# A change to a kernel

A Trainium2 kernel in raw Bass. Each change is traced through the code before it is run; then its result is given, and at the end why.

## The inputs

From the reference program:

~~~python
kernel_name = 'mk_lm_tower_d2_tok_ids512_r4_9b88ed'
~~~

The reference program's inputs, by name, type and shape:

~~~text
x: int32 [4, 512]
L0_tok_token_emb: float32 [128, 128]
L0_tok_time_lin_w: float32 [64]
L0_tok_time_lin_b: float32 [64]
L0_tok_time_w: float32 [64]
L0_tok_time_b: float32 [64]
L0_tok_vel_w1: float32 [64]
L0_tok_vel_b1: float32 [64]
L0_tok_vel_w2: float32 [128, 64]
L0_tok_vel_b2: float32 [128]
L0_tok_vel_ln_g: float32 [128]
L0_tok_vel_ln_b: float32 [128]
L0_tok_dur_lin_w: float32 [64]
L0_tok_dur_lin_b: float32 [64]
L0_tok_dur_w: float32 [64]
L0_tok_dur_b: float32 [64]
L0_attn_Wq: float32 [1024, 128]
L0_attn_Wk: float32 [1024, 128]
L0_attn_Wv: float32 [1024, 128]
L0_attn_Wu: float32 [128, 1024]
L0_ffn_gfc1_w: float32 [128, 128]
L0_ffn_gfc1_b: float32 [128]
L0_ffn_gfc2_w: float32 [8, 128]
L0_ffn_gfc2_b: float32 [8]
L0_ffn_W1: float32 [512, 128]
L0_ffn_b1: float32 [512]
L0_ffn_W2: float32 [128, 512]
L0_ffn_b2: float32 [128]
L0_ffn_ln_g: float32 [128]
L0_ffn_ln_b: float32 [128]
L0_ffn_tv_W1: float32 [8, 512, 128]
L0_ffn_tv_b1: float32 [8, 512]
L0_ffn_tv_W2: float32 [8, 128, 512]
L0_ffn_tv_b2: float32 [8, 128]
L0_ffn_tv_ln_g: float32 [8, 128]
L0_ffn_tv_ln_b: float32 [8, 128]
L1_attn_w_q: float32 [128, 512]
L1_attn_w_k: float32 [128, 512]
L1_attn_w_v: float32 [128, 512]
L1_attn_w_out: float32 [512, 128]
L1_attn_b_out: float32 [128]
L1_ffn_w1: float32 [64, 128, 256]
L1_ffn_b1: float32 [64, 256]
L1_ffn_w2: float32 [64, 256, 128]
L1_ffn_b2: float32 [64, 128]
L1_ffn_router_w: float32 [128, 64]
L1_ffn_router_b: float32 [64]
~~~

## The kernel

This version passes the check below. Parts that the changes do not touch are left out, as marked.

~~~python
import math
import concourse.bass as bass
from concourse import mybir
from contextlib import ExitStack
F32 = mybir.dt.float32
F32R = mybir.dt.float32r
BF16 = mybir.dt.bfloat16
I32 = mybir.dt.int32
ALU = mybir.AluOpType
ACT = mybir.ActivationFunctionType
AX = mybir.AxisListType
B, S, D = 4, 512, 128
T = B * S
NC = T // 512
H = 8
DH1 = 64
F0 = 512
E0 = 8
E, HF, TOPK = 64, 256, 42
DROP = E - TOPK
PADS = -DROP % 8
VC = 6
LN_EPS = 1e-5
LAG = 3
PW = 256
P0 = 4 * F0 // 2 + 5
C_ID, C_ONES, C_MASK = 0, 128, 256
C_IDX, C_POS, C_POW, C_INC, C_VN, C_TN = 384, 390, 392, 424, 456, 496
C_ALL = 498
R_LW, R_LB, R_W, R_B, R_B2, R_G, R_BETA, R_ALL = 0, 128, 256, 384, 512, 640, 768, 896
K_VW1, K_VB1, K_GB1, K_LNG, K_LNB, K_TVG, K_TVB, K_BOUT, K_ALL = 0, 1, 2, 3, 4, 5, 13, 21, 22
def vocabulary_tower(nc, tok, consts, rows, cols, emb, vel_w2t, a0, gfc1t, gfc2t, gfc2b, ffn, a1, rw, rb, ew, eb2,
                     comb_dram, out):
    ctx = ExitStack()
    with ctx:
        def sb(name, shape, dt):
            return ctx.enter_context(nc.sbuf_tensor(name, shape, dt))
        def sem(name):
            return ctx.enter_context(nc.semaphore(name))
        HT = sb("residual", [128, T], F32)
        XN = sb("normed", [128, T], F32)
        XHI = sb("normed_hi", [128, T], F32R)
        XLO = sb("normed_lo", [128, T], F32R)
        CS = sb("constants", [128, C_ALL], F32)
        RW_ = sb("row_params", [128, R_ALL], F32)
        CP = sb("col_params", [128, K_ALL], F32)
        V2T = sb("vel_w2t", [64, 128], F32)
        IDB = sb("ident_bf16", [128, 128], BF16)
        MKB = sb("mask_bf16", [128, 128], BF16)
        FA = sb("arena_f32", [128, 21568], F32)
        RA = sb("arena_f32r", [128, 17408], F32R)
        SM = sb("small", [128, 256], F32)
        def fa(at, n):
            return FA[:, at:at + n]
        def ra(at, n):
            return RA[:, at:at + n]
# ... lines 57 to 59 left out
        SQ = [fa(512 * i, 512) for i in range(NC)]
        TOKI = fa(2048, 2048).bitcast(I32)
        DIST = fa(2048, 2048)
        TOKF = fa(4096, 2048)
        TAB = fa(19501, 768)
        PH = fa(20269, 384)
        KQ = fa(20653, 384)
        VE = fa(21037, 128)
        VH = fa(21165, 40)
        VSQ = fa(21205, 128)
        THI, TLO = ra(0, 768), ra(768, 768)
        OH = [ra(at, 2048) for at in (11264, 13312, 11264, 13312, 9216, 15360)]
        PB = [fa(2048 + 2048 * i, 2048).rearrange("p (i t) -> p i t", i=4) for i in range(2)]
        WL = fa(6144, 4096).rearrange("p (w c) -> p w c", w=4)
        XTM = ra(0, 4096)
        MN = ra(4096, 4096)
        XTB = ra(8192, 1024)
        QHI = [ra(11264 + 1024 * i, 512) for i in range(2)]
        QLO = [ra(11776 + 1024 * i, 512) for i in range(2)]
        PTHI = [ra(13312 + 1024 * i, 512) for i in range(2)]
        PTLO = [ra(13824 + 1024 * i, 512) for i in range(2)]
        OHI = [ra(15360 + 1024 * i, 512) for i in range(2)]
        OLO = [ra(15872 + 1024 * i, 512) for i in range(2)]
        NMAX = SM[:, 0:8]
        DEN = SM[:, 8:16]
        RDEN = SM[:, 16:24]
        TV = fa(10240, 9 * P0).rearrange("p (e c) -> p e c", e=9)
        WM = [fa(2048 + P0 * i, P0) for i in range(2)]
# ... lines 88 to 91 left out
        GMB = fa(20669, 128)
        G1HI, G1LO = ra(0, 128), ra(128, 128)
        WSP = [ra(11264 + 2048 * i, 2048) for i in range(2)]
        H1HI = [ra(at, 512) for at in (15360, 16384, 1024, 2048)]
        H1LO = [ra(at, 512) for at in (15872, 16896, 1536, 2560)]
        UP = [0, 1, 6, 7]
        DG = [fa(7172 + 1024 * i, 1024) for i in range(2)]
        GS = SM[:, 24:28]
        G = SM[:, 32:64].rearrange("p (b e) -> p b e", b=B)
        LNG, LNB = SM[:, 64:65], SM[:, 65:66]
        WRAW = [fa(6144 + 514 * i, 514) for i in range(2)]
        HG = [fa(2048 + 1024 * i, 1024) for i in range(4)]
        CB = [fa(10240 + 2048 * i, 2048) for i in range(2)]
        CT = FA[0:E, 14336:14336 + T]
        LG = fa(16384, 1024).rearrange("p (c e) -> p c e", c=16)
        PR = fa(17408, 1024).rearrange("p (c e) -> p c e", c=16)
        CW = fa(18432, 1024).rearrange("p (c e) -> p c e", c=16)
        KP = fa(19456, 1024).rearrange("p (c e) -> p c e", c=16)
        LW = fa(20480, 16 * (E + PADS)).rearrange("p (c e) -> p c e", c=16)
        RWT = fa(9220, E)
        RBT = fa(9284, E)
        EB2 = FA[0:E, 9348:9348 + 128]
        HHI = [ra(1024 * i, 1024) for i in range(2)]
        HLO = [ra(2048 + 1024 * i, 1024) for i in range(2)]
        WHI = [ra(4096 + 1024 * i, 512) for i in range(2)]
        WLO = [ra(4608 + 1024 * i, 512) for i in range(2)]
        V8 = [SM[:, 184 + 8 * j:192 + 8 * j] for j in range(4)]
        RS16 = SM[:, 80:96]
        MX16 = SM[:, 96:112]
        RP16 = SM[:, 112:128]
        NRP16 = SM[:, 216:232]
        D16 = SM[:, 128:144]
        EPS = SM[:, 144:145]
        ONE = CS[:, C_POW:C_POW + 1]
        TN = CS[:, C_TN:C_TN + 2]
        O1, O2, SEM_, SEMC = SM[:, 148:149], SM[:, 149:150], SM[:, 150:151], SM[:, 151:152]
        VM, VV, VS, VR = SM[:, 152:153], SM[:, 153:154], SM[:, 154:155], SM[:, 155:156]
        RSTD = SM[:, 168:184]
        TVS, T16 = SM[:, 156:158], SM[:, 232:248]
        PS = ctx.enter_context(nc.psum_tensor("banks", [128, 8 * 512], F32))
        def bank(i, n=1):
            return PS[:, 512 * i:512 * (i + n)]
        ld = {k: sem("ld_" + k) for k in ("tok", "const", "rows", "a0", "a1", "ffn", "moe")}
        dve_seq = sem("dve_seq")
        names = """tokens onehot onehot_sq onehot_late onehot_used tab_phase tab_sin vel_gelu vel_e vel_sq vel_std emb_tab emb_mm emb_out
            bf_ready eps_ready
            ln_mean ln_xc ln_sq ln_var ln_std ln_rstd ln_bc ln_out ln_src x_hi x_lo
            xt_mm xt_hi xt_lo mn_mm mn_hi mn_lo
            rden p_pool zero_banks xtb_hi xtb_lo q_mm q_hi q_lo s_mm nmax exp p_done pt_mm pt_hi pt_lo av o_hi o_lo y_mm y_add
            gate_w gate_mm gate_sum gate_bc gate_g gates diag mod_pe mod w_hi w_lo h1_mm h1_act h1_lo y0_mm res0 ln_gain offset
            ffn_out logit_mm router dist inv_sum pair comb comb_t comb_s comb_bc comb_b comb_out
            wsplit h_mm gelu scaled hh hl down final out_done""".split()
        s = {k: sem(k) for k in names}
        wld = [sem(f"ld_expert{i}") for i in range(2)]
        cbd = [sem(f"ld_comb{i}") for i in range(2)]
        block = ctx.enter_context(nc.Block())
        def three(pe, o, w_hi, w_lo, x_hi, x_lo, start, stop, **kw):
            pe.matmul(o, w_hi, x_hi, start=start, stop=False, **kw)
            pe.matmul(o, w_hi, x_lo, start=False, stop=False, **kw)
            return pe.matmul(o, w_lo, x_hi, start=False, stop=stop, **kw)
        def bchunk(t, c):
            return t[:, 512 * c:512 * (c + 1)]
        ORDER = [[3, 2, 1, 0], [0, 1, 2, 3]]
        SBANK = [0, 1, 2, 5]
        def seen(layer, c):
            return 128 * (c + 1) if layer == 0 else 512
        def first_query(layer, j):
            return 128 * j if layer == 0 else 0
        def pair_bank(layer, h):
            return bank((4 if layer == 0 else 0) + h // 2)[:, 256 * (h % 2):256 * (h % 2) + 256]
        @block.sync
        def _(sp):
            sp.dma_start(TOKI, tok.partition_broadcast(128)).then_inc(ld["tok"], 16)
            sp.dma_start(CS[:, :], consts).then_inc(ld["const"], 16)
            sp.dma_start(CP[:, :], cols).then_inc(ld["rows"], 16)
            sp.dma_start(RW_[:, :], rows.partition_broadcast(128)).then_inc(ld["rows"], 16)
            sp.dma_start(TAB[:, 0:128], emb).then_inc(ld["rows"], 16)
            sp.dma_start(V2T[:, :], vel_w2t).then_inc(ld["rows"], 16)
            sp.dma_start(WL, a0).then_inc(ld["a0"], 16)
            sp.dma_start(TV, ffn.rearrange("e p c -> p e c")).then_inc(ld["ffn"], 16)
            sp.wait_ge(s["emb_out"], 4)
            sp.dma_start(GF1, gfc1t).then_inc(ld["ffn"], 16)
            sp.dma_start(GF2, gfc2t).then_inc(ld["ffn"], 16)
            sp.dma_start(GF2B, gfc2b.partition_broadcast(128)).then_inc(ld["ffn"], 16)
            sp.wait_ge(s["mn_lo"], H)
            sp.wait_ge(s["mn_hi"], H)
            sp.dma_start(WL[0:DH1], a1).then_inc(ld["a1"], 16)
            sp.wait_ge(s["mn_lo"], 2 * H)
            sp.wait_ge(s["mn_hi"], 2 * H)
            sp.dma_start(RWT, rw).then_inc(ld["moe"], 16)
            sp.dma_start(RBT, rb.partition_broadcast(128)).then_inc(ld["moe"], 16)
            sp.dma_start(EB2, eb2).then_inc(ld["moe"], 16)
            def weights(e, i):
                sp.dma_start(WRAW[i], ew[bass.ds(e, 1), :, :].rearrange("o p c -> (o p) c")).then_inc(wld[i], 16)
            def shares(e, i):
                sp.dma_start(CB[i], comb_dram[bass.ds(e, 1), :].rearrange("o t -> (o t)").partition_broadcast(128))\
                    .then_inc(cbd[i], 16)
            weights(0, 0)
            weights(1, 1)
            sp.wait_ge(s["comb_s"], 4)
            sp.dma_start(comb_dram, CT).then_inc(s["comb_out"], 16)
            sp.wait_ge(s["comb_out"], 16)
            shares(1, 1)
            def expert(e, i):
                sp.wait_ge(s["gelu"], 4 * (e - 1))
                weights(e, i)
                sp.wait_ge(s["scaled"], 4 * (e - 1))
                shares(e, i)
            with sp.Fori(1, E // 2) as pair:
                expert(2 * pair, 0)
                expert(2 * pair + 1, 1)
            sp.wait_ge(s["final"], NC)
            sp.dma_start(out, HT[:, :]).then_inc(s["out_done"], 16)
            sp.wait_ge(s["out_done"], 16)
        @block.gpsimd
        def _(pool):
            def split_x(n):
                for c in range(NC):
                    pool.wait_ge(s["x_hi"], NC * n + c + 1)
                    nc.gpsimd.tensor_tensor(bchunk(XLO, c), bchunk(XN, c), bchunk(XHI, c).bitcast(F32), ALU.subtract)\
                        .then_inc(s["x_lo"], 1)
            def attention(layer):
                w = [seen(layer, c) for c in ORDER[layer]]
                with pool.Fori(0, B) as b:
                    for h in range(H):
                        for c in range(3):
                            i = h % 2
                            pool.wait_ge(s["rden"], 4 * (H * B * layer + H * b + h) + c + 1)
                            nc.gpsimd.tensor_tensor(PB[i][:, c, 0:w[c]], PB[i][:, c, 0:w[c]],
                                                    RDEN[:, 4 * i + c:4 * i + c + 1].to_broadcast([128, w[c]]),
                                                    ALU.mult).then_inc(s["p_pool"], 1)
            def zero_heads():
                nc.gpsimd.memset(XTB.bitcast(F32), 0.0)
                nc.gpsimd.memset(OHI[0].bitcast(F32), 0.0).then_inc(s["o_hi"], 1)
                nc.gpsimd.memset(PB[1][:, 0:3, :], 0.0).then_inc(s["p_pool"], 3)
                nc.gpsimd.memset(PB[1][:, 3, :], 0.0).then_inc(s["p_done"], 1)
            pool.wait_ge(s["emb_mm"], NC)
            zero_heads()
            split_x(0)
            attention(0)
            split_x(1)
            pool.wait_ge(s["ln_gain"], 2)
            for c in range(NC):
                nc.gpsimd.tensor_tensor(bchunk(HT, c), bchunk(HT, c), LNB.to_broadcast([128, 512]), ALU.add)\
                    .then_inc(s["offset"], 1)
            for m in range(4 * B):
                pool.wait_ge(s["h1_act"], m + 1)
                nc.gpsimd.tensor_tensor(H1LO[m % 4], H1F[m % 4], H1HI[m % 4].bitcast(F32), ALU.subtract)\
                    .then_inc(s["h1_lo"], 1)
            pool.wait_ge(s["res0"], B)
            zero_heads()
            split_x(2)
            for c in range(NC):
                nc.gpsimd.tensor_tensor(bchunk(HT, c), bchunk(HT, c),
                                        CP[:, K_BOUT:K_BOUT + 1].to_broadcast([128, 512]), ALU.add)\
                    .then_inc(s["offset"], 1)
            attention(1)
            split_x(3)
            def split_weights(e, i):
                pool.wait_ge(wld[i], 8 * (e - i) + 16)
                nc.gpsimd.tensor_tensor(WHI[i], WRAW[i][:, 0:512], ONE.to_broadcast([128, 512]), ALU.mult)\
                    .then_inc(s["pair"], 1)
                pool.wait_ge(s["pair"], e + 1)
                nc.gpsimd.tensor_tensor(WLO[i], WRAW[i][:, 0:512], WHI[i].bitcast(F32), ALU.subtract)\
                    .then_inc(s["wsplit"], 1)
            for e in range(2):
                split_weights(e, e)
            with pool.Fori(1, E // 2) as pair:
                for i in range(2):
                    pool.wait_ge(s["down"], 4 * (2 * pair + i) - 4)
                    split_weights(2 * pair + i, i)
        @block.scalar
        def _(act):
            A = nc.scalar.activation
            def head_matrices(layer):
                scale = 1 / math.sqrt(D) if layer == 0 else 1 / math.sqrt(DH1)
                for h in range(0, H, 2):
                    act.wait_ge(s["mn_mm"], H * layer + h + 2)
                    for g in (h, h + 1):
                        m = pair_bank(layer, g)
                        A(MN[:, 512 * g:512 * g + 128], m[:, 0:128], ACT.Copy, scale=scale)
                        A(MN[:, 512 * g + 256:512 * g + 384], m[:, 128:256], ACT.Copy).then_inc(s["mn_hi"], 1)
            act.wait_ge(ld["tok"], 16)
            A(TOKF, TOKI, ACT.Relu).then_inc(s["tokens"], 1)
            act.wait_ge(ld["rows"], 64)
            act.wait_ge(ld["const"], 16)
            A(VH[0:64], CS[0:64, C_VN:C_VN + 40], ACT.Gelu, bias=CP[0:64, K_VB1:K_VB1 + 1],
              scale=CP[0:64, K_VW1:K_VW1 + 1]).then_inc(s["vel_gelu"], 1)
            def onehot(k):
                if k > 4:
                    act.wait_ge(s["onehot_late"], k - 4)
                A(DIST, TOKF, ACT.Square, bias=CS[:, C_IDX + k:C_IDX + k + 1], scale=-1.0).then_inc(s["onehot_sq"], 1)
                act.wait_ge(s["onehot_sq"], k - 3)
                A(OH[k], DIST, ACT.Relu, bias=ONE, scale=-1.0).then_inc(s["onehot_late"], 1)
            act.wait_ge(s["tokens"], 1)
            onehot(4)
# ... lines 288 to 296 left out
            for c in range(NC):
                act.wait_ge(s["emb_mm"], c + 1)
                A(bchunk(HT, c), bank(c), ACT.Copy).then_inc(s["emb_out"], 1)
            def norm(n, split=None):
                def square(c):
                    act.wait_ge(s["ln_xc"], NC * n + c + 1)
                    A(SQ[c], bchunk(XN, c), ACT.Square).then_inc(s["ln_sq"], 1)
                def root(c):
                    act.wait_ge(s["ln_var"], NC * n + c + 1)
                    A(RSTD[:, 4 * c:4 * c + 4], bank(4 + c)[:, 0:4], ACT.Sqrt, bias=EPS)\
                        .then_inc(s["ln_std"], 1)
# ... lines 308 to 311 left out
                root(NC - 1)
                if split is not None:
                    for c in range(NC):
                        act.wait_ge(s["ln_out"], NC * n + c + 1)
                        A(bchunk(XHI, c), bchunk(XN, c), ACT.Copy).then_inc(s["x_hi"], 1)
            def tokens_out(layer):
                for c in range(NC):
                    act.wait_ge(s["xt_mm"], NC * layer + c + 1)
                    A(XTM[:, 1024 * c:1024 * c + 512], bank(4 + c), ACT.Copy).then_inc(s["xt_hi"], 1)
            def attention(layer):
                w = [seen(layer, c) for c in ORDER[layer]]
                lo = [first_query(layer, j) for j in ORDER[layer]]
                def query(n, i):
                    act.wait_ge(s["q_mm"], n)
                    A(QHI[i], bank(0), ACT.Copy).then_inc(s["q_hi"], 1)
                query((H * B + 1) * layer + 1, 0)
                tokens_out(layer)
                def step(b, h, first, second):
                    i, v = h % 2, H * b + h
                    one, two = H * B * layer + v, (H * B + 1) * layer + v
                    def part(j):
                        act.wait_ge(s["pt_mm"], 4 * two + j + 1)
                        if j >= 2:
                            act.wait_ge(s["av"], 4 * two + j - 1)
                        A(PTHI[j % 2][:, lo[j]:512], bank(3 + j % 2)[:, lo[j]:512], ACT.Copy).then_inc(s["pt_hi"], 1)
                    def exps(c):
                        act.wait_ge(s["nmax"], 4 * one + c + 1)
                        A(PB[i][:, c, 0:w[c]], bank(SBANK[c])[:, 0:w[c]], ACT.Exp, bias=NMAX[:, 4 * i + c:4 * i + c + 1],
                          accum_out=DEN[:, 4 * i + c:4 * i + c + 1]).then_inc(s["exp"], 1)
                    if second:
                        part(0)
                        part(1)
                    if first:
                        exps(0)
                        exps(1)
                    if second:
                        part(2)
                    if first:
                        exps(2)
                    if second:
                        part(3)
                    if first:
                        query(two + 2, 1 - i)
                    if first:
                        exps(3)
                    if second:
                        act.wait_ge(s["av"], 4 * two + 4)
                        A(OHI[1 - i], bank(6), ACT.Copy).then_inc(s["o_hi"], 1)
                    if first and h == 0:
                        A(XTB[:, 0:512], XTM.bitcast(F32)[:, bass.ds(1024 * b, 512)], ACT.Copy).then_inc(s["xtb_hi"], 1)
                A(SM[:, 146:147], EPS, ACT.Exp)
                with act.Fori(0, B) as b:
                    for h in range(H):
                        step(b, h, True, True)
                step(B, 0, False, True)
                step(B, 1, False, False)
# ... lines 368 to 377 left out
            def diagonals(b):
                act.wait_ge(s["gates"], b + 1)
                for e in range(E0):
                    ins = A(DG[b % 2][:, 128 * e:128 * (e + 1)], ident, ACT.Identity, scale=G[:, b, e:e + 1])
                ins.then_inc(s["diag"], 1)
# ... lines 383 to 417 left out
            def hi_part(m, k):
                act.wait_ge(s["scaled"], m + 1)
                if not isinstance(m, int) or m >= 2:
                    act.wait_ge(s["down"], m - 1)
                A(HHI[k % 2], HG[k % 4], ACT.Copy).then_inc(s["hh"], 1)
            for k in range(4):
                act.wait_ge(s["h_mm"], k + 1)
                A(HG[k % 4], bank(4 + 2 * (k % 2), 2), ACT.Gelu, bias=WRAW[0][:, 512 + k // 2:513 + k // 2])\
                    .then_inc(s["gelu"], 1)
            for c in range(NC):
                act.wait_ge(s["comb_t"], c + 1)
# ... lines 429 to 434 left out
            def expert(e, i):
                for k in range(4):
                    m = 4 * e + k
                    act.wait_ge(s["h_mm"], m + 1)
                    act.wait_ge(s["hl"], m - 3)
                    g = A(HG[k % 4], bank(4 + 2 * (k % 2), 2), ACT.Gelu, bias=WRAW[i][:, 512 + k // 2:513 + k // 2])
                    g.then_inc(s["gelu"], 1)
                    hi_part(m - 1, k + 3)
            expert(1, 1)
            with act.Fori(1, E // 2) as pair:
                expert(2 * pair, 0)
                expert(2 * pair + 1, 1)
            hi_part(4 * E - 1, 3)
        @block.vector
        def _(dve):
            V = nc.vector
            seq = [0]
            def link(ins):
                seq[0] += 1
                ins.then_inc(dve_seq, 1)
                dve.wait_ge(dve_seq, seq[0])
            def head_matrices(layer):
                scale = 1 / math.sqrt(D) if layer == 0 else 1 / math.sqrt(DH1)
                for h in range(0, H, 2):
                    dve.wait_ge(s["mn_hi"], H * layer + h + 2)
                    for g in (h, h + 1):
                        m = pair_bank(layer, g)
                        V.scalar_tensor_tensor(MN[:, 512 * g + 128:512 * g + 256], m[:, 0:128], scale,
                                               MN[:, 512 * g:512 * g + 128].bitcast(F32), ALU.mult, ALU.subtract)
                        V.tensor_tensor(MN[:, 512 * g + 384:512 * g + 512], m[:, 128:256],
                                        MN[:, 512 * g + 256:512 * g + 384].bitcast(F32), ALU.subtract)\
                            .then_inc(s["mn_lo"], 1)
            V.memset(EPS, LN_EPS).then_inc(s["eps_ready"], 1)
# ... lines 468 to 470 left out
            def onehot(k):
                if k >= 2:
                    dve.wait_ge(s["onehot_used"], k - 1)
                V.tensor_scalar(OH[k], TOKF, CS[:, C_IDX + k:C_IDX + k + 1], None, ALU.is_equal)\
                    .then_inc(s["onehot"], 1)
# ... lines 476 to 481 left out
            for kind in range(2):
                for j in range(2):
                    o = 64 * kind
                    V.scalar_tensor_tensor(tab[:, 1 + 2 * kind + j, 0:64], RW_[:, R_LW + o:R_LW + o + 64], TN[:, j:j + 1],
                                           RW_[:, R_LB + o:R_LB + o + 64], ALU.mult, ALU.add)
                    V.scalar_tensor_tensor(PH[:, 128 * kind + 64 * j:128 * kind + 64 * j + 64],
                                           RW_[:, R_W + o:R_W + o + 64], TN[:, j:j + 1],
                                           RW_[:, R_B + o:R_B + o + 64], ALU.mult, ALU.add)
            p0 = pos[:, 0:1]
            link(V.tensor_scalar(O1, p0, 12.0, None, ALU.is_ge))
            link(V.scalar_tensor_tensor(O2, p0, 24.0, O1, ALU.is_ge, ALU.add))
            link(V.scalar_tensor_tensor(SEM_, O2, -12.0, p0, ALU.mult, ALU.add))
            link(V.tensor_scalar(SEMC, SEM_, math.pi / 6.0, None, ALU.mult))
            pn = PH[:, 256:384].rearrange("p (i a b) -> p i a b", a=2, b=2)
            kn = KQ[:, 256:384].rearrange("p (i a b) -> p i a b", a=2, b=2)
            for b_ in range(2):
                V.tensor_scalar(pn[:, :, 0, b_], CS[:, C_POW:C_POW + 32], O2, None, ALU.mult)
                last = V.tensor_scalar(pn[:, :, 1, b_], CS[:, C_INC:C_INC + 32], SEMC, None, ALU.mult)
            link(last)
            link(V.tensor_scalar(KQ, PH, 1 / (2 * math.pi), None, ALU.mult))
# ... lines 502 to 511 left out
            link(V.reduce_sum(VM[0:40], ve, AX.X))
            link(V.tensor_scalar(VM[0:40], VM[0:40], 1.0 / D, None, ALU.mult))
            link(V.tensor_scalar(ve, ve, VM[0:40], None, ALU.subtract))
            link(V.tensor_tensor(VSQ[0:40], ve, ve, ALU.mult))
            link(V.reduce_sum(VR[0:40], VSQ[0:40], AX.X))
            V.tensor_scalar(VV[0:40], VR[0:40], 1.0 / D, None, ALU.mult).then_inc(s["vel_sq"], 1)
            dve.wait_ge(s["vel_std"], 1)
            link(V.reciprocal(VS[0:40], VS[0:40]))
            link(V.tensor_scalar(ve, ve, VS[0:40], None, ALU.mult))
            link(V.tensor_tensor(ve, ve, RW_[0:40, R_G:R_G + 128], ALU.mult))
            dve.wait_ge(s["tab_sin"], 2)
            link(V.tensor_tensor(tab[32:40, 5, :], ve[32:40], RW_[32:40, R_BETA:R_BETA + 128], ALU.add))
            link(V.tensor_copy(THI, TAB))
            V.tensor_tensor(TLO, TAB, THI.bitcast(F32), ALU.subtract).then_inc(s["emb_tab"], 1)
            onehot(2)
            onehot(3)
            head_matrices(0)
            def norm(n, src, gain=None):
                def center(c):
                    dve.wait_ge(s["ln_mean"], NC * n + c + 1)
                    V.tensor_tensor(bchunk(XN, c), bchunk(src, c), bank(c), ALU.subtract).then_inc(s["ln_xc"], 1)
                def invert(c):
                    dve.wait_ge(s["ln_std"], NC * n + c + 1)
                    V.reciprocal(RSTD[:, 4 * c:4 * c + 4], RSTD[:, 4 * c:4 * c + 4]).then_inc(s["ln_rstd"], 1)
                def scale(c):
                    dve.wait_ge(s["ln_bc"], NC * n + c + 1)
                    if gain is None:
                        ins = V.tensor_tensor(bchunk(XN, c), bchunk(XN, c), bank(c), ALU.mult)
                    else:
                        ins = V.scalar_tensor_tensor(bchunk(XN, c), bchunk(XN, c), gain, bank(c), ALU.mult, ALU.mult)
                    ins.then_inc(s["ln_out"], 1)
                for c in range(NC):
# ... lines 544 to 549 left out
            def tokens_out(layer):
                for c in range(NC):
                    dve.wait_ge(s["xt_hi"], NC * layer + c + 1)
                    V.tensor_tensor(XTM[:, 1024 * c + 512:1024 * (c + 1)], bank(4 + c),
                                    XTM[:, 1024 * c:1024 * c + 512].bitcast(F32), ALU.subtract).then_inc(s["xt_lo"], 1)
            def attention(layer):
                w = [seen(layer, c) for c in ORDER[layer]]
                lo = [first_query(layer, j) for j in ORDER[layer]]
                def query(n, i):
                    dve.wait_ge(s["q_hi"], n)
                    V.tensor_tensor(QLO[i], bank(0), QHI[i].bitcast(F32), ALU.subtract).then_inc(s["q_lo"], 1)
                query((H * B + 1) * layer + 1, 0)
                tokens_out(layer)
                dve.wait_ge(s["zero_banks"], layer + 1)
                def step(b, h, first, second):
                    i, v = h % 2, H * b + h
                    one, two = H * B * layer + v, (H * B + 1) * layer + v
                    def part(j):
                        dve.wait_ge(s["pt_hi"], 4 * two + j + 1)
                        V.tensor_tensor(PTLO[j % 2][:, lo[j]:512], bank(3 + j % 2)[:, lo[j]:512],
                                        PTHI[j % 2][:, lo[j]:512].bitcast(F32), ALU.subtract).then_inc(s["pt_lo"], 1)
                    def top(c):
                        dve.wait_ge(s["s_mm"], 4 * one + c + 1)
                        V.tensor_reduce(NMAX[:, 4 * i + c:4 * i + c + 1], bank(SBANK[c])[:, 0:w[c]], AX.X, ALU.max,
                                        negate=True).then_inc(s["nmax"], 1)
                    def over(c):
                        col = slice(4 * i + c, 4 * i + c + 1)
                        dve.wait_ge(s["exp"], 4 * one + c + 1)
                        V.reciprocal(RDEN[:, col], DEN[:, col]).then_inc(s["rden"], 1)
                    dve.wait_ge(s["o_hi"], (H * B + 2) * layer + v + 1)
                    V.tensor_tensor(OLO[i], bank(6), OHI[i].bitcast(F32), ALU.subtract).then_inc(s["o_lo"], 1)
                    if first:
                        top(0)
# ... lines 583 to 586 left out
                    if h == 1:
                        at = bass.ds(512 * ((b + B - 1) % B), 512) if not isinstance(b, int) else slice(1536, 2048)
                        dve.wait_ge(s["y_mm"], (B + 1) * layer + b + 1)
                        if layer == 1:
                            dve.wait_ge(s["offset"], 2 * NC)
                        V.tensor_tensor(HT[:, at], bank(7), HT[:, at], ALU.add).then_inc(s["y_add"], 1)
                    if first:
                        over(0)
# ... lines 595 to 602 left out
                    if first:
# ... lines 604 to 607 left out
                        V.tensor_scalar(PB[i][:, 3, 0:w[3]], PB[i][:, 3, 0:w[3]], RDEN[:, 4 * i + 3:4 * i + 4], None,
                                        ALU.mult).then_inc(s["p_done"], 1)
                    if first and h == 0:
                        dve.wait_ge(s["av"], 4 * two + 4)
# ... lines 612 to 617 left out
                step(B, 1, False, False)
            norm(0, HT)
            attention(0)
            norm(1, HT)
            head_matrices(1)
            for k, (col, base, o) in enumerate(((K_TVG, K_LNG, LNG), (K_TVB, K_LNB, LNB))):
                T8 = T16[:, 8 * k:8 * k + 8]
                link(V.tensor_scalar(T8, CP[:, col:col + E0], CP[:, base:base + 1], None, ALU.subtract))
                link(V.reduce_sum(TVS[:, k:k + 1], T8, AX.X))
                V.scalar_tensor_tensor(o, TVS[:, k:k + 1], 0.03, CP[:, base:base + 1], ALU.mult, ALU.add)\
                    .then_inc(s["ln_gain"], 1)
            dve.wait_ge(s["gate_w"], 1)
            V.tensor_tensor(G1LO, GF1, G1HI.bitcast(F32), ALU.subtract).then_inc(s["gate_w"], 1)
            def gates(b):
                dve.wait_ge(s["gate_sum"], b + 1)
                if b:
                    dve.wait_ge(s["gate_g"], b)
                V.tensor_scalar(GMB, GS[:, b:b + 1].to_broadcast([128, 128]), 1.0 / S, None, ALU.mult)\
                    .then_inc(s["gate_bc"], 1)
                dve.wait_ge(s["gate_g"], b + 1)
                V.tensor_tensor(G[:, b, :], bank(0)[:, 8 * b:8 * b + 8], GF2B, ALU.add).then_inc(s["gates"], 1)
            def modulate(b):
                if b >= 2:
                    dve.wait_ge(s["res0"], b - 1)
                    dve.wait_ge(s["h1_act"], 4 * (b - 1))
                dve.wait_ge(s["gates"], b + 1)
                w = WM[b % 2][:, PW:P0]
                for e in range(E0):
                    ins = V.scalar_tensor_tensor(w, TV[:, 1 + e, PW:P0], G[:, b, e:e + 1],
                                                 TV[:, 0, PW:P0] if e == 0 else w, ALU.mult, ALU.add)
                    if e < E0 - 1:
                        link(ins)
                ins.then_inc(s["mod"], 1)
            def finish(b):
                dve.wait_ge(s["y0_mm"], 4 * (b + 1))
                V.scalar_tensor_tensor(bchunk(XN, b), bank(2 + b % 2), WM[b % 2][:, 1028:1029], bchunk(XN, b),
                                       ALU.add, ALU.add).then_inc(s["res0"], 1)
            gates(0)
            for b in range(B):
# ... lines 657 to 661 left out
                V.tensor_tensor(WSP[b % 2][:, 1024:1024 + PW], bank(4 + b % 2)[:, 0:PW], WSP[b % 2][:, 0:PW].bitcast(F32),
                                ALU.subtract)
                V.tensor_tensor(WSP[b % 2][:, 1024 + PW:2048], WM[b % 2][:, PW:1024],
                                WSP[b % 2][:, PW:1024].bitcast(F32), ALU.subtract).then_inc(s["w_lo"], 1)
                if b >= 1:
                    finish(b - 1)
            finish(B - 1)
            norm(2, XN, LNG)
            for c in range(NC):
                dve.wait_ge(s["ln_out"], NC * 2 + c + 1)
                dve.wait_ge(s["offset"], c + 1)
                ins = V.tensor_tensor(bchunk(HT, c), bchunk(HT, c), bchunk(XN, c), ALU.add)
                ins.then_inc(s["ffn_out"], 1)
            norm(3, HT)
            attention(1)
            norm(4, HT)
            dve.wait_ge(s["logit_mm"], 1)
            dve.wait_ge(ld["moe"], 48)
            def over(x):
                return x.unsqueeze(2).to_broadcast([128, 16, E])
            V.memset(LW[:, :, E:E + PADS], 1e30)
            link(V.tensor_tensor(LG, bank(4, 2).rearrange("p (c e) -> p c e", c=16),
                                 RBT.unsqueeze(1).to_broadcast([128, 16, E]), ALU.add))
            link(V.tensor_reduce(MX16, LG, AX.X, ALU.max))
            link(V.tensor_tensor(LG, LG, over(MX16), ALU.subtract))
            V.tensor_scalar(LG, LG, -87.33654, None, ALU.max).then_inc(s["router"], 1)
            dve.wait_ge(s["router"], 1)
            link(V.tensor_scalar(LW[:, :, 0:E], LG, -1.0, None, ALU.mult))
            free = [0]
            def drop(q):
# ... lines 692 to 703 left out
            def share(q):
                cw, col = CW[:, 4 * q:4 * q + 4, :], slice(4 * q, 4 * q + 4)
                dve.wait_ge(dve_seq, seq[0])
                dve.wait_ge(s["dist"], q + 2)
                link(V.scalar_tensor_tensor(cw, LW[:, 4 * q:4 * q + 4, 0:E], 0.0, cw, ALU.is_ge, ALU.mult))
                link(V.reduce_sum(D16[:, col], cw, AX.X))
                link(V.reciprocal(D16[:, col], D16[:, col]))
                V.tensor_tensor(cw, cw, D16[:, col].unsqueeze(2).to_broadcast([128, 4, E]), ALU.mult)\
                    .then_inc(s["comb"], 1)
            drop(0)
            drop(1)
            dve.wait_ge(s["dist"], 1)
            link(V.reciprocal(RP16, RS16))
            V.tensor_scalar(NRP16, RP16, -1.0, None, ALU.mult).then_inc(s["inv_sum"], 1)
            drop(2)
            share(0)
# ... lines 720 to 722 left out
            share(3)
            def lo_part(m, k):
                dve.wait_ge(s["hh"], m + 1)
                V.tensor_tensor(HLO[k % 2], HG[k % 4], HHI[k % 2].bitcast(F32), ALU.subtract).then_inc(s["hl"], 1)
            def weigh(m, k, i):
                dve.wait_ge(s["gelu"], m + 1)
                V.tensor_tensor(HG[k % 4], HG[k % 4], CB[i][:, 1024 * (k % 2):1024 * (k % 2) + 1024], ALU.mult)\
                    .then_inc(s["scaled"], 1)
            def expert(e, i, first=False):
                for k in range(4):
                    m = 4 * e + k
                    if first and k == 0:
                        dve.wait_ge(s["comb_b"], NC)
                    elif k == 0:
                        dve.wait_ge(cbd[i], 8 * (e + i))
                    weigh(m, k, i)
                    if not (first and k == 0):
                        lo_part(m - 1, k + 3)
            expert(0, 0, True)
            expert(1, 1)
            with dve.Fori(1, E // 2) as pair:
                expert(2 * pair, 0)
                expert(2 * pair + 1, 1)
            lo_part(4 * E - 1, 3)
            dve.wait_ge(s["down"], 4 * E)
            for c in range(NC):
                V.tensor_tensor(bchunk(HT, c), bchunk(HT, c), bank(c), ALU.add).then_inc(s["final"], 1)
        @block.tensor
        def _(pe):
            def head_matrices(layer):
                k = 128 if layer == 0 else DH1
                pe.wait_ge(ld["a0" if layer == 0 else "a1"], 16)
                if layer == 1:
                    pe.wait_ge(s["ln_out"], 2 * NC)
                for h in range(H):
                    hs = slice(128 * h, 128 * (h + 1))
                    m = pair_bank(layer, h)
                    pe.matmul(m[:, 0:128], WL[0:k, 0, hs], WL[0:k, 1, hs], start=True, stop=True)
                    pe.matmul(m[:, 128:256], WL[0:k, 2, hs], WL[0:k, 3, hs], start=True, stop=True)\
                        .then_inc(s["mn_mm"], 1)
            pe.wait_ge(ld["rows"], 64)
            pe.wait_ge(s["vel_gelu"], 1)
            pe.matmul(bank(0)[0:40, 0:128], VH[0:64], V2T[:, :], start=True, stop=True).then_inc(s["vel_e"], 1)
            head_matrices(0)
            pe.wait_ge(s["emb_tab"], 1)
            for k in range(VC):
                if k < 4:
                    pe.wait_ge(s["onehot"], k + 1)
                else:
                    pe.wait_ge(s["onehot_late"], k - 3)
                for c in range(NC):
# ... lines 774 to 781 left out
            def norm(n, src, ready):
                def var(c):
                    pe.wait_ge(s["ln_sq"], NC * n + c + 1)
                    for j in range(4):
                        ins = pe.matmul(bank(4 + c)[:, j:j + 1], SQ[c][:, 128 * j:128 * (j + 1)], mean_w[:, 0:1],
                                        start=True, stop=True)
                    ins.then_inc(s["ln_var"], 1)
                def spread(c):
                    pe.wait_ge(s["ln_rstd"], NC * n + c + 1)
                    for j in range(4):
                        ins = pe.transpose(bank(c)[:, 128 * j:128 * (j + 1)],
                                           RSTD[:, 4 * c + j:4 * c + j + 1].to_broadcast([128, 128]), ident)
                    ins.then_inc(s["ln_bc"], 1)
                if n == 0:
# ... lines 796 to 804 left out
            def tokens_out(layer):
                n = 0 if layer == 0 else 3
                for c in range(NC):
                    pe.wait_ge(s["ln_out"], NC * n + c + 1)
                    for j in range(4):
                        ins = pe.transpose(bank(4 + c)[:, 128 * j:128 * (j + 1)],
                                           XN[:, 512 * c + 128 * j:512 * c + 128 * (j + 1)], ident)
                    ins.then_inc(s["xt_mm"], 1)
            def attention(layer):
                x_lo = NC * (0 if layer == 0 else 2)
                pe.wait_ge(s["x_lo"], x_lo + 1)
                pe.wait_ge(s["mn_lo"], H * (layer + 1))
                def query(b, h):
                    m = MN[:, 512 * h:512 * h + 256]
                    at = bass.ds(512 * b, 512)
                    three(pe, bank(0), m[:, 0:128], m[:, 128:256], XHI[:, at], XLO[:, at], True, True)\
                        .then_inc(s["q_mm"], 1)
# ... lines 822 to 826 left out
                def step(b, h, first, second):
                    i, v = h % 2, H * b + h
                    one, two = H * B * layer + v, (H * B + 1) * layer + v
                    def turn(k):
# ... lines 831 to 833 left out
                        elif k == 0:
                            pe.wait_ge(s["p_pool"], 3 * (one + layer + 1))
                        if k == (3 if layer == 0 else 0):
                            pe.wait_ge(s["p_done"], one + layer + 1)
                        if k >= 2:
                            pe.wait_ge(s["pt_lo"], 4 * two + k - 1)
                        for c in range(j if layer == 0 else 0, 4):
                            ins = pe.transpose(bank(3 + k % 2)[:, 128 * c:128 * (c + 1)],
                                               PB[1 - i][:, ORDER[layer].index(c), 128 * j:128 * (j + 1)], ident)
                        ins.then_inc(s["pt_mm"], 1)
                    def scores(k, hi=True, lo=True):
# ... lines 845 to 850 left out
                        elif h == 0:
                            pe.wait_ge(s["p_done"], one + layer + 1)
                        else:
                            pe.wait_ge(s["exp"], 4 * (one - 1) + k + 1)
                        if k == 1 and hi:
                            pe.wait_ge(s["q_hi"], two + 1)
                        qs = slice(128 * c, 128 * (c + 1))
                        o = bank(SBANK[k])[:, 0:w]
                        xh = XHI[:, bass.ds(512 * b, w)]
# ... lines 860 to 881 left out
                    def project():
                        g = (h - 2) % H
                        pe.wait_ge(s["o_lo"], (H * B + 2) * layer + v + 1)
                        if g == 0:
                            pe.wait_ge(s["y_add"], (B + 1) * layer + b + 1)
                        n = MN[:, 512 * g + 256:512 * g + 512]
                        ins = three(pe, bank(7), n[:, 0:128], n[:, 128:256], OHI[i], OLO[i], g == 0, g == H - 1,
                                    skip_group_check=True)
                        if g == H - 1:
                            ins.then_inc(s["y_mm"], 1)
# ... lines 892 to 906 left out
                    if first:
# ... lines 908 to 910 left out
                        pe.wait_ge(s["exp"], 4 * one + 1)
                        query((b + 1) % B if h == H - 1 else b, (h + 1) % H)
                    if second:
                        mix(2)
# ... lines 915 to 919 left out
                step(B, 1, False, False)
            norm(0, HT, lambda c: pe.wait_ge(s["emb_out"], NC))
            tokens_out(0)
            attention(0)
            norm(1, HT, lambda c: pe.wait_ge(s["y_add"], B + 1))
            head_matrices(1)
            pe.wait_ge(s["gate_w"], 2)
# ... lines 927 to 929 left out
            def gates(b):
                pe.wait_ge(s["gate_bc"], b + 1)
                pe.matmul(bank(0)[:, 8 * b:8 * b + 8], GMB, GF2, start=True, stop=True).then_inc(s["gate_g"], 1)
            gates(0)
            def up(m):
                b, j = m // 4, m % 4
                if j == 0:
                    pe.wait_ge(s["w_lo"], b + 1)
                if m >= 4:
                    pe.wait_ge(s["h1_act"], m - 3)
                w = WSP[b % 2]
                three(pe, bank(UP[j]), w[:, 128 * j:128 * (j + 1)], w[:, 1024 + 128 * j:1024 + 128 * (j + 1)],
                      bchunk(XHI, b), bchunk(XLO, b), True, True).then_inc(s["h1_mm"], 1)
            def down0(m):
                b, j = m // 4, m % 4
                if j == 0 and b >= 2:
                    pe.wait_ge(s["res0"], b - 1)
                pe.wait_ge(s["h1_lo"], m + 1)
                w = WSP[b % 2]
                three(pe, bank(2 + b % 2), w[:, 512 + 128 * j:512 + 128 * (j + 1)],
                      w[:, 1536 + 128 * j:1536 + 128 * (j + 1)], H1HI[j], H1LO[j], j == 0, j == 3)\
                    .then_inc(s["y0_mm"], 1)
            def modulate(b):
                o = bank(4 + b % 2)[:, 0:PW]
                if b < 2:
                    pe.wait_ge(s["gate_sum"], NC)
                else:
                    pe.wait_ge(s["w_lo"], b - 1)
                pe.matmul(o, ident, TV[:, 0, 0:PW], start=True, stop=False)
                pe.wait_ge(s["diag"], b + 1)
                for e in range(E0):
                    ins = pe.matmul(o, DG[b % 2][:, 128 * e:128 * (e + 1)], TV[:, 1 + e, 0:PW], start=False,
                                    stop=e == E0 - 1)
                ins.then_inc(s["mod_pe"], 1)
# ... lines 964 to 973 left out
            norm(2, XN, lambda c: pe.wait_ge(s["res0"], B))
            norm(3, HT, lambda c: pe.wait_ge(s["ffn_out"], c + 1))
            tokens_out(1)
            attention(1)
            norm(4, HT, lambda c: pe.wait_ge(s["y_add"], 2 * (B + 1)))
            pe.wait_ge(ld["moe"], 48)
            for c in range(16):
                if c % 4 == 0:
                    pe.wait_ge(s["ln_out"], 4 * NC + c // 4 + 1)
                ins = pe.matmul(PS[:, 2048 + E * c:2048 + E * (c + 1)], XN[:, 128 * c:128 * (c + 1)], RWT, start=True,
                                stop=True)
            ins.then_inc(s["logit_mm"], 1)
            def rise(m, k, i):
                if not isinstance(m, int) or m >= 2:
                    pe.wait_ge(s["gelu"], m - 1)
                f = slice(128 * (k // 2), 128 * (k // 2 + 1))
                for j in range(2):
                    c = 2 * (k % 2) + j
                    ins = three(pe, bank(4 + 2 * (k % 2) + j), WHI[i][:, f], WLO[i][:, f], bchunk(XHI, c), bchunk(XLO, c),
                                True, True)
                ins.then_inc(s["h_mm"], 1)
            def fall(m, k, i, last=False):
                pe.wait_ge(s["hl"], m + 1)
                f = slice(256 + 128 * (k // 2), 256 + 128 * (k // 2 + 1))
                for j in range(2):
                    c = 2 * (k % 2) + j
                    h = slice(512 * j, 512 * (j + 1))
                    ins = three(pe, bank(c), WHI[i][:, f], WLO[i][:, f], HHI[k % 2][:, h], HLO[k % 2][:, h], False, last,
                                skip_group_check=True)
                ins.then_inc(s["down"], 1)
            def expert(e, i):
                pe.wait_ge(s["wsplit"], e + 1)
                for k in range(4):
                    rise(4 * e + k, k, i)
                    fall(4 * e + k - LAG, (k - LAG) % 4, i if k >= LAG else 1 - i)
            pe.wait_ge(s["x_lo"], 4 * NC)
            pe.wait_ge(s["wsplit"], 1)
            pe.wait_ge(s["router"], 1)
            for k in range(4):
                rise(k, k, 0)
            for c in range(NC):
                pe.wait_ge(s["comb"], c + 1)
                for j in range(4):
                    ins = pe.transpose(bank(c)[0:E, 128 * j:128 * (j + 1)], CW[:, 4 * c + j, :], ident)
                ins.then_inc(s["comb_t"], 1)
                pe.wait_ge(s["gelu"], 3 if c < 2 else 4)
                for j in range(4):
                    ins = pe.transpose(bank(4 + c)[:, 128 * j:128 * (j + 1)],
                                       CW[:, 4 * c + j, 0:1].to_broadcast([128, 128]), ident)
                ins.then_inc(s["comb_bc"], 1)
            for c in range(NC):
                pe.wait_ge(s["comb_s"], c + 1)
                pe.matmul(bank(c), EB2, CT[:, 512 * c:512 * (c + 1)], start=True, stop=False, skip_group_check=True)
            fall(0, 0, 0)
            pe.wait_ge(s["comb_b"], NC)
            expert(1, 1)
            with pe.Fori(1, E // 2) as pair:
                expert(2 * pair, 0)
                expert(2 * pair + 1, 1)
            for m in range(4 * E - LAG, 4 * E):
                fall(m, m % 4, 1, last=m >= 4 * E - 2)
def kernel(**inputs):
    import numpy as np
    import concourse.bacc as bacc
    from concourse.bass_utils import run_bass_kernel_spmd
    x = {k: np.asarray(v) for k, v in inputs.items()}
    f = np.float32
    consts = np.zeros((128, C_ALL), f)
    p = np.arange(128)
    consts[:, C_ID:C_ID + 128] = np.eye(128)
    consts[:, C_ONES:C_ONES + 128] = 1.0 / D
    consts[:, C_MASK:C_MASK + 128] = np.where(p[None, :] <= p[:, None], 0.0, -1e30)
    for k, (first, n) in enumerate(((0, 128), (128, 125), (253, 125), (418, 125), (543, 125), (378, 40))):
        consts[:, C_IDX + k] = np.where(p < n, first + p, -1)
    consts[:, C_POS] = p
    consts[:, C_TN] = p / 250
    consts[:, C_TN + 1] = (125 + p) / 250
    consts[:, C_POW:C_POW + 32] = 0.5 ** np.arange(32)
# ... lines 1052 to 1066 left out
    def by_head(w, n):
        return w.reshape(H, n, -1).transpose(1, 0, 2).reshape(n, -1)
# ... lines 1069 to 1072 left out
    def modulated(w1, w2, b1, b2):
        return np.concatenate([w1.T, w2.T.reshape(4, 128, D).transpose(1, 0, 2).reshape(128, -1),
                               b1.reshape(4, 128).T, b2[:, None]], 1)
# ... lines 1076 to 1089 left out
    args = [nc.dram_tensor("in_" + k, v.shape, mybir.dt.from_np(v.dtype), kind="ExternalInput").ap()
            for k, v in given.items()]
    comb = nc.dram_tensor("comb", (E, T), F32, kind="Internal").ap()
    out = nc.dram_tensor("out", (D, T), F32, kind="ExternalOutput").ap()
# ... lines 1094 to 1097 left out
~~~

## The check

Each version is built for the chip and then run in the instruction-level simulator with its race detector on. The run must end, and the outputs must be finite and agree with the reference within bounds. A version can fail by a data race, a semaphore race, a deadlock, NaN or inf, wrong values, a read of memory that it has not written, or a refusal by the build. The simulator fills memory that was never written with NaN and refuses most reads of bytes that still belong to an earlier tile. The race detector takes semaphore waits and drains, with what follows from them, as order. Queue order serves between TensorE's matmuls and transposes, except in the row-tile case below; on another engine it does not order a compute instruction's write after an earlier compute instruction's read, whatever the distance. It also counts as data races, when nothing orders them, two engines on one PSUM bank and 32-partition quadrant, reads included; two matmuls from different row tiles of one tiling mode into one bank and quadrant; and two Pool instructions in which different Q7 cores both read or both write the same 16 partitions, the cores being counted from each operand's start partition. A wait on an engine's compute instruction covers its earlier compute instructions. Most reads of SBUF or PSUM bytes last written under another tensor's name are refused, padding included.

## Change 1, to the kernel above

~~~diff
--- before.py
+++ after.py
@@ -140,7 +140,7 @@
             rden p_pool zero_banks xtb_hi xtb_lo q_mm q_hi q_lo s_mm nmax exp p_done pt_mm pt_hi pt_lo av o_hi o_lo y_mm y_add
             gate_w gate_mm gate_sum gate_bc gate_g gates diag mod_pe mod w_hi w_lo h1_mm h1_act h1_lo y0_mm res0 ln_gain offset
             ffn_out logit_mm router dist inv_sum pair comb comb_t comb_s comb_bc comb_b comb_out
-            wsplit h_mm gelu scaled hh hl down final out_done""".split()
+            wsplit1 wsplit2 h_mm gelu scaled hh hl down final out_done""".split()
         s = {k: sem(k) for k in names}
         wld = [sem(f"ld_expert{i}") for i in range(2)]
         cbd = [sem(f"ld_comb{i}") for i in range(2)]
@@ -200,9 +200,11 @@
             with sp.Fori(1, E // 2) as pair:
                 expert(2 * pair, 0)
                 expert(2 * pair + 1, 1)
-            sp.wait_ge(s["final"], NC)
-            sp.dma_start(out, HT[:, :]).then_inc(s["out_done"], 16)
-            sp.wait_ge(s["out_done"], 16)
+            for half in range(2):
+                sp.wait_ge(s["final"], 2 * half + 2)
+                sp.dma_start(out[:, T // 2 * half:T // 2 * (half + 1)], HT[:, T // 2 * half:T // 2 * (half + 1)])\
+                    .then_inc(s["out_done"], 16)
+            sp.wait_ge(s["out_done"], 32)
         @block.gpsimd
         def _(pool):
             def split_x(n):
@@ -247,19 +249,25 @@
                     .then_inc(s["offset"], 1)
             attention(1)
             split_x(3)
-            def split_weights(e, i):
-                pool.wait_ge(wld[i], 8 * (e - i) + 16)
-                nc.gpsimd.tensor_tensor(WHI[i], WRAW[i][:, 0:512], ONE.to_broadcast([128, 512]), ALU.mult)\
+            def split_weights(e, i, w):
+                c = slice(256 * w, 256 * w + 256)
+                nc.gpsimd.tensor_tensor(WHI[i][:, c], WRAW[i][:, c], ONE.to_broadcast([128, 256]), ALU.mult)\
                     .then_inc(s["pair"], 1)
-                pool.wait_ge(s["pair"], e + 1)
-                nc.gpsimd.tensor_tensor(WLO[i], WRAW[i][:, 0:512], WHI[i].bitcast(F32), ALU.subtract)\
-                    .then_inc(s["wsplit"], 1)
+                pool.wait_ge(s["pair"], 2 * e + w + 1)
+                nc.gpsimd.tensor_tensor(WLO[i][:, c], WRAW[i][:, c], WHI[i][:, c].bitcast(F32), ALU.subtract)\
+                    .then_inc(s["wsplit2" if w else "wsplit1"], 1)
             for e in range(2):
-                split_weights(e, e)
+                pool.wait_ge(wld[e], 16)
+                split_weights(e, e, 0)
+                split_weights(e, e, 1)
             with pool.Fori(1, E // 2) as pair:
                 for i in range(2):
-                    pool.wait_ge(s["down"], 4 * (2 * pair + i) - 4)
-                    split_weights(2 * pair + i, i)
+                    e = 2 * pair + i
+                    pool.wait_ge(wld[i], 8 * (e - i) + 16)
+                    pool.wait_ge(s["h_mm"], 4 * e - 4)
+                    split_weights(e, i, 0)
+                    pool.wait_ge(s["down"], 4 * e - 4)
+                    split_weights(e, i, 1)
         @block.scalar
         def _(act):
             A = nc.scalar.activation
@@ -744,8 +752,8 @@
                 expert(2 * pair, 0)
                 expert(2 * pair + 1, 1)
             lo_part(4 * E - 1, 3)
-            dve.wait_ge(s["down"], 4 * E)
             for c in range(NC):
+                dve.wait_ge(s["down"], 4 * E - 1 + c // 2)
                 V.tensor_tensor(bchunk(HT, c), bchunk(HT, c), bank(c), ALU.add).then_inc(s["final"], 1)
         @block.tensor
         def _(pe):
@@ -1002,12 +1010,14 @@
                                 skip_group_check=True)
                 ins.then_inc(s["down"], 1)
             def expert(e, i):
-                pe.wait_ge(s["wsplit"], e + 1)
+                pe.wait_ge(s["wsplit1"], e + 1)
                 for k in range(4):
+                    if k == LAG:
+                        pe.wait_ge(s["wsplit2"], e + 1)
                     rise(4 * e + k, k, i)
                     fall(4 * e + k - LAG, (k - LAG) % 4, i if k >= LAG else 1 - i)
             pe.wait_ge(s["x_lo"], 4 * NC)
-            pe.wait_ge(s["wsplit"], 1)
+            pe.wait_ge(s["wsplit1"], 1)
             pe.wait_ge(s["router"], 1)
             for k in range(4):
                 rise(k, k, 0)
@@ -1024,6 +1034,7 @@
             for c in range(NC):
                 pe.wait_ge(s["comb_s"], c + 1)
                 pe.matmul(bank(c), EB2, CT[:, 512 * c:512 * (c + 1)], start=True, stop=False, skip_group_check=True)
+            pe.wait_ge(s["wsplit2"], 1)
             fall(0, 0, 0)
             pe.wait_ge(s["comb_b"], NC)
             expert(1, 1)
~~~

### Trace

1. The diff, hunk by hunk.
 - Names: `wsplit` becomes `wsplit1` and `wsplit2`.
 - SP tail: one store of `HT` becomes two half stores, gated by `final` at 2 and 4. `out_done` ends at 32.
 - Pool: `split_weights` now works on 256 columns of `WRAW`, `WHI` and `WLO`. It uses `pair` at 2e+w+1, and has new waits on `h_mm` and `down`.
 - DVE tail: the wait on `down` is now per bank, 4E-1+c//2.
 - PE `expert`: waits `wsplit1` first, and `wsplit2` before k == 3.
 - PE prologue: `wsplit1` at 1 before the four rises, and `wsplit2` at 1 before `fall(0, 0, 0)`.

2. Output halves. At half 0, SP waits `final` at 2, so DVE has finished c = 0 and 1, columns 0 to 1023, which is exactly `T // 2 * half` up to 1024. At half 1 it waits for 4. The two stores are disjoint in both DRAM and SBUF, and only the full count of 32 is waited on. As the Trainium skill's page on DMA says, only the full increments show that all data has landed, and 32 needs both DMAs complete. This place is sound.

3. DVE tail. The last falls are m = 253, 254 and 255. m = 254 has k = 2, so c = 2*(2%2)+j = 0, 1. m = 255 has k = 3 and banks 2, 3. The wait for c = 0, 1 is 255, and fall 254 brings `down` to 255. For c = 2, 3 it is 256. Does DVE read a bank that PE still writes? While DVE reads banks 0 and 1, PE can only be writing banks 2 and 3. The `last=m >= 4 * E - 2` line agrees with that split.

4. Column halves. `rise` takes `f` as 0:128 or 128:256. `fall` takes 256:384 or 384:512. So half 0 serves the rises and half 1 the falls. `ONE.to_broadcast([128, 256])` matches the new slice width, and all operands are in SBUF.

5. `pair`. For e = 0 the waits are 1 and 2, for e = 1 they are 3 and 4, and for e = 2 they are 5 and 6. Every mult adds one, so each wait is met by its own mult. For e = 63, w = 1 the count is 128, and 64 experts times 2 is 128.

6. Does Pool overwrite half 0 of `WHI[i]` while PE reads it? At e = 2, `pool.wait_ge(s["h_mm"], 4 * e - 4)` asks for 4, and rises 0 to 3 are expert 0's. At e = 3 it asks for 8, covering rises 4 to 7 of expert 1. At e = 63 it asks for 248, the last rise of expert 61 being m = 247. Half 1 is guarded by `down` at 4e-4. For e = 2 that is falls 0 to 3, all of expert 0. Pool's own earlier subtracts that read `WHI` are covered too, since PE waited on `wsplit1` before those rises and on `wsplit2` before those falls.

7. Deadlock? PE needs `wsplit1` at 3 for expert 2, and Pool needs `h_mm` at 4 plus the load. For `wsplit2`, Pool needs `down` at 4, given by fall(3) inside expert 1 at k = 2 (m = 6 - 3). PE asks for `wsplit2` at 3 only in expert 2, k = 3. The falls at k = 0 to 2 of expert 2 use `1 - i`, covered by `wsplit2` at 2. No cycle appears.

8. The load that refills `WRAW[i]`. SP's `expert(e, i)` runs `sp.wait_ge(s["gelu"], 4 * (e - 1))` and then `weights(e, i)`, writing all 514 columns. Pool reads columns 0:512 of that buffer in four instructions. Is each of the four ordered before the load?
 - e = 3, slot 1: `gelu` at 8 needs h_mm 8, rise(7). That is expert 1's k = 3, and PE passed `pe.wait_ge(s["wsplit2"], 2)` before it. Both halves of expert 1 had been read.
 - Middle trip e = 32: `gelu` at 124, rise(123), is expert 30's k = 3, after `wsplit2` at 31. Ordered.
 - e = 63: `gelu` at 248, rise(247), after `wsplit2` at 62. Ordered.
 - e = 2, slot 0: `gelu` at 4 needs h_mm 4, rise(3). Rises 0 to 3 are in the prologue, behind `pe.wait_ge(s["wsplit1"], 1)` but behind no wait on `wsplit2`. `wsplit2` at 1 is first waited on after the `comb_s` loop, just before `fall(0, 0, 0)`.

9. Does another chain close e = 2? SP's earlier waits are `comb_s` at 4 and `comb_out` at 16. PE itself waits for `comb_s` at 1 to 4 before it reaches `pe.wait_ge(s["wsplit2"], 1)`, so those increments cannot depend on PE having passed that wait. PE also waits `gelu` at 3 and 4 in the comb loop, again before it. `comb_out` is only the DMA of `CT`. `shares(1, 1)` adds no wait. The `scaled` wait in SP's `expert` comes after `weights(e, i)`, too late. The lines left out of ACT and DVE (`drop` partly) cannot alter this through PE, and the new names occur in no hunk of ACT or DVE. The Pool instructions of `split_weights(0, 0, 1)` come after the one that raises `wsplit1` to 1, so a wait on that value covers only the earlier ones.

10. The old order was `pe.wait_ge(s["wsplit"], 1)` before rise(0), with `wsplit` raised by the last Pool instruction reading `WRAW[0]`. That carried through `h_mm` and `gelu` to SP. Now the mult and the subtract on `WRAW[0][:, 256:512]` of expert 0 are unordered against the DMA of expert 2 into the same bytes. In time the Pool reads probably finish long before, since the load comes after the whole comb phase, so the values would likely stay right. The detector goes by order and not by time, however, and no wait or drain supplies that order.

11. Other effects of the same gap: `wld[0]` at 16 is waited on before the second load can be issued, since `wsplit1` is after it. No semaphore race follows.

12. Weighing. The steady loop, the tail and the output halves hold. The one open pair is at the first trip, e = 2: the SP write of `WRAW[0]` against Pool's second-half reads for expert 0. It follows from the code's waits on every schedule. The forecast is a data race reported on the raw weight buffer.

Verdict before the run: it fails with a data race (chance of passing: 7 in 100).

### Result

The version failed with a data race.

~~~text
RaceCondition: Single-core race (core 0)
WRITE(arena_f32) without proper synchronization with prior op READ(arena_f32) which is Pool instruction #249, but this WRITE is only synchronized with Pool instructions through #247. The current op is SDMA packets on HWDGE queue of SP (qSPDynamicHW) engines 0,1,2,3,4,5,6,7,8,9,10,11,12,13,14,15 (#19 on engine 0).
Prior Instruction I-487 :  PL TensorTensor wait:S[pair]>=2 out=[dt.float32r@arena_f32r_set+4864:[[17408, 128], [1, 256]]] in=[dt.float32@arena_f32_set+6400:[[21568, 128], [1, 256]], dt.float32@arena_f32r_set+4352:[[17408, 128], [1, 256]]] op=AluOpType.subtract  update:S[wsplit2]++1
Current Instruction I-94 :  SP DMACopy out=[dt.float32@arena_f32_set+6144:[[21568, 128], [1, 514]], R64[SP_bcreg0_lo:SP_bcreg0_hi]] in=[dt.float32@in_ew_set:R[SP_tmp_92][[514, 128], [1, 514]], R64[SP_bcreg0_lo:SP_bcreg0_hi]] queue=qSPDynamicHW mode=Copy oob_is_err=True cce_op=AluOpType.bypass single_packet=False ant_dge_precooked=True  update:S[ld_expert0]+=16
~~~

## Trying a fix

Step 8 found this: I-487, Pool #249, is expert 0's second-half subtract raising `wsplit2`; I-94 reloads `WRAW[0]`, ordered only through #247. Rise 3 must follow `wsplit2` at 1, as `expert` already arranges, so the wait moves there, keeping three rises early.

~~~diff
--- before.py
+++ after.py
@@ -1021,4 +1021,6 @@
             pe.wait_ge(s["router"], 1)
             for k in range(4):
+                if k == LAG:
+                    pe.wait_ge(s["wsplit2"], 1)
                 rise(k, k, 0)
             for c in range(NC):
@@ -1035,5 +1037,4 @@
                 pe.wait_ge(s["comb_s"], c + 1)
                 pe.matmul(bank(c), EB2, CT[:, 512 * c:512 * (c + 1)], start=True, stop=False, skip_group_check=True)
-            pe.wait_ge(s["wsplit2"], 1)
             fall(0, 0, 0)
             pe.wait_ge(s["comb_b"], NC)
~~~

SP's load of expert 2 waits for `gelu` at 4, hence for rise 3, which now follows `wsplit2` at 1 and both second-half Pool reads. `fall(0, 0, 0)` stays behind the same wait. Pool needs only the first load and its own `pair` counts to raise it, so no cycle forms. The remaining risk is a second fault in the split waits that this race hid; the counts recomputed for later experts and the tail hold. Chance of passing: 92 in 100.

The patched version passed the check.

The patched version passes in the simulator and was not run on a chip. The patch cures the fault: SP now gets the missing order through rise 3. It gives up that rise's start ahead of `wsplit2`, as the later experts do; the transposes of the comb loop and the `EB2` matmuls, which change 1 had ahead of that wait, now follow it too. "Pool needs only the first load and its own `pair` counts" omits `split_x(3)`, which PE already awaits through `x_lo`. Nor is rise 3 the only place, as "must" suggests: an untried one is SP's `expert`, waiting `wsplit2` at e - 1.

## Why change 1 failed

The deciding rule comes from the check: semaphore waits, with what follows from them, have to order SP's DMA after Pool's reads. In the passing kernel the full-width subtract raised `wsplit` before `rise(0)`, so `gelu` carried that order.

On a chip the order is missing too: the Trainium skill's architecture page calls unsynchronised concurrent access a real hazard. Whether the load could actually overtake two short Pool instructions is not run and doubtful.

The trace in hindsight. The forecast was right, and by the real cause. Steps 8 and 9 decided it: step 8 isolated e = 2, slot 0, and step 9 showed that PE's `wsplit2` wait comes too late for SP.

One slip is in step 9: "SP's earlier waits are `comb_s` at 4 and `comb_out` at 16" omits the waits on `emb_out`, `mn_lo` and `mn_hi`; all come earlier still and none depends on `wsplit2`. Another is in step 1: the wait on `down` is not new. The Pool loop already had it at the same value, 4e-4, and the change only moves it between the two halves; the wait on `h_mm` is new. Neither slip touches the verdict.

Step 9 partly rests on left-out ACT and DVE lines. The message settles that doubt. The pass of the patched version is consistent with steps 2, 3 and 7 on the output halves, the DVE tail and the split waits, though no run tested those hunks alone.

To carry over. When one completion semaphore is split in two so that a consumer can start early, recheck each third party that relied on the consumer's progress, such as the DMA refilling the raw buffer, and test the prologue trips apart from the steady loop.
